# A change to a kernel

A Trainium2 kernel in raw Bass. Each change is traced through the code before it is run; then its result is given, and at the end why.

## The inputs

From the reference program:

~~~python
kernel_name = 'mk_seq_postln_d2_jaxref_r8_4bf7a7'
~~~

The reference program's inputs, by name, type and shape:

~~~text
L0_attn_x: float32 [4, 512, 128]
L0_attn_wq: float32 [1024, 128]
L0_attn_w_kv_down: float32 [64, 128]
L0_attn_w_k_up: float32 [1024, 64]
L0_attn_w_v_up: float32 [1024, 64]
L0_attn_wo: float32 [128, 1024]
L0_ffn_keys: float32 [16, 128]
L0_ffn_w1: float32 [16, 512, 128]
L0_ffn_b1: float32 [16, 512]
L0_ffn_w2: float32 [16, 128, 512]
L0_ffn_b2: float32 [16, 128]
L0_ffn_rw: float32 [16, 128]
L0_ffn_rb: float32 [16]
L1_attn_Wq: float32 [128, 128]
L1_attn_Wk: float32 [128, 128]
L1_attn_Wv: float32 [128, 128]
L1_ffn_wqkv: float32 [2, 128, 1536]
L1_ffn_q_scale: float32 [2, 64]
L1_ffn_k_scale: float32 [2, 64]
L1_ffn_wo: float32 [2, 512, 128]
L1_ffn_ln_g: float32 [2, 128]
L1_ffn_ln_b: float32 [2, 128]
L1_ffn_w1: float32 [2, 128, 682]
L1_ffn_b1: float32 [2, 682]
L1_ffn_w2: float32 [2, 341, 128]
L1_ffn_b2: float32 [2, 128]
~~~

## The kernel

This version passes the check below. Parts that the changes do not touch are left out, as marked.

~~~python
from collections import namedtuple
from contextlib import ExitStack
import numpy as np
import concourse.bass as bass
from concourse import mybir
ALU = mybir.AluOpType
ACT = mybir.ActivationFunctionType
AX = mybir.AxisListType
F32 = mybir.dt.float32
BF16 = mybir.dt.bfloat16
F32R = mybir.dt.float32r
I32 = mybir.dt.int32
U32 = mybir.dt.uint32
P = 128
NB = 4
S = 512
D = 128
TPB = S // P
NT = NB * TPB
EPS = 1e-5
HD0 = 64
NP0 = 8
# ... lines 23 to 25 left out
NE = 16
FF = 512
FB = FF // P
TOPK = 4
PADID = NB * S * TOPK
# ... lines 31 to 36 stand in the diff
NH1 = 16
# ... lines 38 to 49 left out
class Preloaded:
    def __init__(self, nc, ctx, io):
        self.loads = []
        def tile(name, shape, dt=F32):
            return ctx.enter_context(nc.sbuf_tensor("pre_" + name, shape, dt))
        def load(dst, src):
            self.loads.append((dst, src))
# ... lines 57 to 85 left out
def wait_past(eng, sem, count):
    if not isinstance(count, int) or count > 0:
        eng.wait_ge(sem, count)
class HeadTiles:
    def __init__(self, nc, ctx):
        def sb(name, shape, dt=F32):
            return ctx.enter_context(nc.sbuf_tensor("a_" + name, shape, dt))
# ... lines 93 to 115 left out
def front(nc, ctx, io, keep, heads, y):
    def sb(name, shape, dt=F32):
        return ctx.enter_context(nc.sbuf_tensor("m_" + name, shape, dt, side="right"))
    def sem(name):
        return nc.alloc_semaphore("a_" + name)
    ps = keep["ps"]
# ... lines 122 to 124 left out
    x, xT, ident = keep["x"], keep["xT"], keep["ident"]
    first, head = keep["first"], keep["head"]
# ... lines 127 to 133 left out
    y_d = nc.dram_tensor("m_y_d", (NB * S * TOPK + 2 * NE * P, D), F32).ap()
# ... lines 135 to 137 left out
    rows = sb("rows", [P, TPB, TOPK, ROW])
    xr = sb("xr", [P, RING, ROW])
    yo = sb("yo", [P, RING, D])
    xgT = sb("xgT", [P, 2, P])
# ... lines 142 to 148 stand in the diff
    stats = sb("stats", [P, 2, NT, 6])
    mv = sb("mv", [P, 2, NT, 2])
    var = sb("var", [P, 2, NT])
    rstd = sb("rstd", [P, 2, NT])
    nmean = sb("nmean", [P, 2, NT])
    nbias = sb("nbias", [P, 2, NT])
# ... lines 155 to 162 left out
    gates = sb("gates", [P, NT, NE])
    gatesT = sb("gatesT", [NE, S])
    sel = sb("sel", [P, TPB, NE])
    seen = sb("seen", [P, TPB + 1, NE])
    pos = sb("pos", [P, TPB, NE])
# ... lines 168 to 179 stand in the diff
    k_ld = sem("k_ld")
# ... lines 181 to 184 left out
    route_ld = sem("route_ld")
    head_ld = sem("head_ld")
# ... lines 187 to 213 left out
    consts = sem("consts")
# ... lines 215 to 220 left out
    rstd_done = sem("rstd_done")
# ... lines 222 to 241 left out
    tab_step = sem("tab_step")
# ... lines 243 to 246 left out
    gT_ev = sem("gT_ev")
    b2_mm = sem("b2_mm")
    b2_add = sem("b2_add")
    w1_ld = [sem(f"w1_ld{k}") for k in range(WRING)]
    xr_ld = [sem(f"xr_ld{k}") for k in range(RING)]
    y_sent = [sem(f"y_sent{k}") for k in range(RING)]
# ... lines 253 to 257 left out
    down_ev = sem("down_ev")
    y_ld = [sem(f"y_ld{b}") for b in range(NB)]
    sum_step = sem("sum_step")
    sum_done = sem("sum_done")
    fin_norm = sem("fin_norm")
# ... lines 263 to 273 stand in the diff
        return (TPB - p) * P
    def score_ps(n, p, j):
        return ps[:, 1 + (NU * n + 2 * p + j) % 3, :]
    def tiles(b):
        return slice(b * TPB, (b + 1) * TPB)
    def routed(n):
# ... lines 280 to 285 stand in the diff
    def table_at(j, c):
        k, i = part_of(j)
        return tab_row[0:1, k, 2 * i + c:2 * i + c + 1]
    def xg_ps(j):
# ... lines 290 to 297 stand in the diff
    def _(sp):
        def load(dst, src, done):
            sp.dma_start(dst, src).then_inc(done, 16)
        def load_later(dst, src):
            sp.dma_start(dst, src).then_inc(o_ld, 16)
# ... lines 303 to 310 left out
        load(cmask[:, :], io["cmask"], const_ld)
        load(identb[:, :], io["identb"], const_ld)
        load(xT[:, 1:NB, :], io["xT"][:, S:NB * S].rearrange("c (b n) -> c b n", b=NB - 1), lat_ld)
        load_later(wv[:, :, :], io["wv"].rearrange("(h q) l -> q h l", q=P))
# ... lines 315 to 324 stand in the diff
        for e in range(NE):
            load(rows_d[e * NT * P:(e + 1) * NT * P, :].rearrange("(t p) c -> t (p c)", p=P),
                 io["pad"][e:e + 1, :].broadcast_to([NT, P * ROW]), fill_ld)
        load(rows_d[NE * NT * P:(NE * NT + NE) * P, :].rearrange("(e p) c -> e (p c)", p=P), io["pad"][NE:2 * NE, :], fill_ld)
        load(y_d[0:NT * TOPK * P, :].rearrange("(t p) d -> t p d", p=P), io["zeros"].broadcast_to([NT * TOPK, P, D]),
             fill_ld)
        def ids_in(b):
            if b:
                sp.wait_ge(sent, 16 * TPB * TOPK * b)
            with nc.allow_non_contiguous_dma(reason="one number a row"):
                load(rows[:, :, :, D:D + 1], io["ids"][:, tiles(b), :, None], id_ld)
# ... lines 336 to 358 left out
        sp.wait_ge(fill_ld, 16 * NFILL)
        sp.wait_ge(tab_ld[0], 16)
        for j in range(AHEAD):
# ... lines 362 to 379 stand in the diff
                sp.wait_ge(tab_ld[2], 16)
            if j + AHEAD < NTILE:
# ... lines 382 to 392 stand in the diff
    @block.gpsimd
    def _(pool):
        nc.gpsimd.memset(ones[:, :], 1.0).then_inc(consts, 1)
# ... lines 396 to 406 left out
        def deviation(i, b):
# ... lines 408 to 428 left out
        def send(b, first, last):
# ... lines 430 to 446 left out
        def send_out(j):
            pool.wait_ge(down_ev, j + 1)
            nc.gpsimd.indirect_dma_start(
                out=y_d, out_offset=bass.IndirectOffsetOnAxis(ap=xr[:, j % RING, D:D + 1].bitcast(U32), axis=0),
                in_=yo[:, j % RING, :], in_offset=None).then_inc(y_sent[j % RING], 16)
        rope_sum(0, 0)
        rope_sum(0, 1)
        nc.gpsimd.memset(eps[:, :], EPS).then_inc(consts, 1)
# ... lines 455 to 463 stand in the diff
                rope_sum(n + 1, 0)
# ... lines 465 to 480 left out
        send(LASTB - 1, 6, 11)
# ... lines 482 to 494 stand in the diff
        nc.scalar.activation(wqk[:, :, P:2 * P], ps[:, 2:4, :].rearrange("p a (h n) -> p (a h) n", n=P),
                             ACT.Copy).then_inc(set_ev, 1)
        def copy_qkT(n, w):
            act.wait_ge(qkT_mm, 2 * n + w + 1)
            nc.scalar.activation(qkT[:, n % 2, w, :], qk_ps, ACT.Copy).then_inc(qkT_ev, 1)
        def exp(n, p, j):
# ... lines 501 to 504 left out
            nc.scalar.activation(prob[:, u % 4, 0:width(p)], score_ps(n, p, j)[:, 0:width(p)], ACT.Exp,
                                 bias=negmax[:, u:u + 1], scale=-1.0,
# ... lines 507 to 514 left out
        def normalise(b, i):
# ... lines 516 to 518 left out
            nc.scalar.activation(x[:, t, :], x[:, t, :], ACT.Identity, scale=rstd[:, 0, t:t + 1],
                                 bias=nbias[:, 0, t:t + 1]).then_inc(norm_done, 1)
        def copy_xT(b):
            act.wait_ge(turn_mm, b + 1)
            nc.scalar.activation(xT[:, b, :], m_ps, ACT.Copy).then_inc(turn_ev, 1)
        def exp_top(b):
            act.wait_ge(top_sub, b + 1)
            nc.scalar.activation(tope[:, :, :], tops[:, :, :], ACT.Exp).then_inc(top_exp, 1)
# ... lines 527 to 547 stand in the diff
        copy_qkT(0, 0)
# ... lines 549 to 592 left out
        for j in range(NTILE):
            gelus(j)
# ... lines 595 to 618 stand in the diff
        dve.wait_ge(q_ld, 32)
        nc.vector.tensor_scalar(wqk[:, 0, 0:P], wqk[:, 0, 0:P], SCALE, None, ALU.mult).then_inc(wq_scaled, 1)
        nc.vector.tensor_scalar(wqk[:, 1:NP0, 0:P], wqk[:, 1:NP0, 0:P], SCALE, None, ALU.mult
                                ).then_inc(wq_scaled, 1)
        dve.wait_ge(rope_ld, 32)
        def rope(n, w):
            h = HD0 // 2
            src = qk_ps.rearrange("p (t g d) -> p t g d", t=TPB, d=HD0)
# ... lines 627 to 654 left out
        def add_y(n):
            dve.wait_ge(y_mm, n + 1)
            wait_past(dve, y_add, n)
            ts = tiles(n // NP0)
            nc.vector.tensor_tensor(x[:, ts, :], m_ps.rearrange("p (t d) -> p t d", d=D), x[:, ts, :],
                                    ALU.add).then_inc(y_add, 1)
# ... lines 661 to 672 stand in the diff
                ins = nc.vector.bn_aggr(mv[:, i, t, :], stats[:, i, t, :])
            ins.then_inc(mv_done, 1)
        def route_bias():
            dve.wait_ge(sq_mm, 1)
            nc.vector.tensor_tensor(rbias[:, :], rb[:, :], ps[:, 7, 0:NE], ALU.subtract).then_inc(bias_done, 1)
        def take_logits(b):
            dve.wait_ge(lg_mm, b + 1)
            dve.wait_ge(bias_done, 1)
            nc.vector.tensor_tensor(logits[:, :, :], m_ps[:, 0:TPB * NE].rearrange("p (t e) -> p t e", e=NE),
                                    rbias[:, None, :].broadcast_to([P, TPB, NE]), ALU.add).then_inc(lg_ev, 1)
        def tops_of(b):
            dve.wait_ge(lg_ev, b + 1)
            for t in range(TPB):
                nc.vector.max(top[:, t, :], logits[:, t, :]).then_inc(top_done, 1)
# ... lines 687 to 692 stand in the diff
            nc.vector.tensor_copy(topf[:, :, :], topi[:, :, 0:TOPK]).then_inc(topf_done, 1)
        def choose(b):
            done = 7 * b
            dve.wait_ge(topf_done, b + 1)
            nc.vector.tensor_tensor(hit[:, :, :, :], topf[:, :, :, None].broadcast_to([P, TPB, TOPK, NE]),
                                    iota[:, None, None, :].broadcast_to([P, TPB, TOPK, NE]), ALU.is_equal
                                    ).then_inc(pick_step, 1)
# ... lines 700 to 710 stand in the diff
                                        ).then_inc(pick_step, 1)
        def weights(b):
            done = 3 * b
# ... lines 714 to 722 left out
        def spread_gates(b):
            dve.wait_ge(gate_step, 3 * (b + 1))
            nc.vector.tensor_tensor(hitw[:, :, :, :], hit[:, :, :, :],
                                    rows[:, :, :, D + 1:D + 2].broadcast_to([P, TPB, TOPK, NE]), ALU.mult
                                    ).then_inc(wide_step, 1)
            dve.wait_ge(wide_step, b + 1)
            nc.vector.tensor_reduce(gates[:, tiles(b), :], hitw[:, :, :, :].rearrange("p t k e -> p t e k"), AX.X,
                                    ALU.add).then_inc(gates_done, 1)
# ... lines 731 to 735 left out
        def slots(b):
# ... lines 737 to 741 left out
            nc.vector.tensor_reduce(slotf[:, :, :], hitp[:, :, :, :], AX.X, ALU.add).then_inc(slot_step, 1)
# ... lines 743 to 797 stand in the diff
            nc.vector.tensor_tensor(x[:, tiles(b), :], m_ps.rearrange("p (t d) -> p t d", d=D), x[:, tiles(b), :],
                                    ALU.add).then_inc(b2_add, 1)
# ... lines 800 to 803 left out
        def weigh(j):
            dve.wait_ge(down_mm, j + 1)
            if j >= RING:
# ... lines 807 to 822 stand in the diff
        for n in range(NI):
# ... lines 824 to 851 left out
            if b >= 0:
                if h == 1:
# ... lines 854 to 861 stand in the diff
                if h == 7:
# ... lines 863 to 870 stand in the diff
# ... lines 871 to 876 left out
        moments(0, LASTB)
        for j in range(NTILE):
# ... lines 879 to 919 stand in the diff
    def _(pe):
        def project(n, w):
# ... lines 922 to 1005 left out
        def value_weights():
# ... lines 1007 to 1012 left out
# ... lines 1013 to 1019 stand in the diff
            pe.wait_ge(norm_done, TPB * (b + 1))
            pe.wait_ge(y_add, NP0 * (b + 1) + 2 if b < LASTB else NI)
# ... lines 1022 to 1040 left out
                             ).then_inc(rank_mm, 1)
# ... lines 1042 to 1053 stand in the diff
            ins.then_inc(b2_mm, 1)
        def turn_rows(j):
            pe.wait_ge(xr_ld[j % RING], 16 * (j // RING + 1))
# ... lines 1057 to 1074 left out
        def down(j):
# ... lines 1076 to 1082 left out
            else:
                pe.wait_ge(down_ev, j - 1)
            pe.wait_ge(gelu_done, FB * (j + 1))
            for f in range(FB):
                ins = nc.tensor.matmul(down_ps(j), hid[:, j % 2, f, :],
# ... lines 1088 to 1104 stand in the diff
        pe.wait_ge(wq_scaled, 1)
        project(0, 0)
# ... lines 1107 to 1170 left out
        for j in range(NTILE):
            if j + 2 < NTILE:
                turn_rows(j + 2)
# ... lines 1174 to 1209 stand in the diff
    def __init__(self, nc, ctx, keep):
        self.nc, self.keep, self.ps = nc, keep, keep["ps"]
        def sb(name, shape, dt=F32):
            return ctx.enter_context(nc.sbuf_tensor("c_sb_" + name, shape, dt))
# ... lines 1214 to 1225 left out
        self.st_done = sem("st_done")
# ... lines 1227 to 1229 left out
        self.sh_mm = sem("sh_mm")
# ... lines 1231 to 1237 stand in the diff
        first = self.keep["first"]
        if m and w:
            pe.wait_ge(self.st_done, 3)
        self.nc.tensor.matmul(self.product(m, w), (first.wq, first.wk)[w][:, m * P:(m + 1) * P],
                              self.keep["xT"][:, 0, :], start=True, stop=True).then_inc(self.qk_mm, 1)
    def max_scores(self, pe, k):
# ... lines 1244 to 1260 left out
    def leading(self, act, m, w):
        act.wait_ge(self.qk_mm, 2 * m + w + 1)
        if m:
            act.wait_ge(self.st_done, w + 1)
        c = 2 * w * NB
        self.nc.scalar.activation(self.lead[:, w, :], self.product(m, w), ACT.Copy,
                                  scale=self.keep["first"].rot[:, c:c + 1]).then_inc(self.lead_ev, 1)
# ... lines 1268 to 1270 left out
    def remain(self, dve, m, w):
        dve.wait_ge(self.lead_ev, 2 * m + w + 1)
        c = (2 * w + 1) * NB
        self.nc.vector.scalar_tensor_tensor(self.st[:, w, m, :], self.product(m, w), self.keep["first"].rot[:, c:c + 1],
                                            self.lead[:, w, :], ALU.mult, ALU.subtract).then_inc(self.st_done, 1)
    def maxima(self, dve, k):
        g = 2 * (k % 2)
        dve.wait_ge(self.max_mm, 2 * k + 2)
        self.nc.vector.tensor_reduce(self.negmax[:, 0, k // 2, g:g + 2],
                                     self.ps[:, self.bank(k, 0):self.bank(k, 0) + 2, :], AX.X, ALU.max, negate=True
                                     ).then_inc(self.max_done, 2)
# ... lines 1282 to 1288 left out
def attention1(nc, keep, tiles):
    def sb(name, shape, dt=F32):
        return tiles.tile("c_sb_" + name, shape, dt)
    def sem(name):
        return nc.alloc_semaphore("c_" + name)
    ps = keep["ps"]
# ... lines 1295 to 1297 left out
    head = keep["head"]
    lead, st, negmax, shp, shT, oneb = head.lead, head.st, head.negmax, head.shp, head.shT, head.oneb
    qk_mm, lead_ev, st_done = head.qk_mm, head.lead_ev, head.st_done
# ... lines 1301 to 1316 left out
    x, xT, xs, ident = keep["x"], keep["xT"], keep["xT_full"], keep["ident"]
# ... lines 1318 to 1333 left out
    rstd_done = sem("rstd_done")
# ... lines 1335 to 1342 left out
    AHEAD = 11
# ... lines 1344 to 1355 left out
        last = turn - 1
# ... lines 1357 to 1392 left out
        def deviation(b):
            t = slice(b * TPB, (b + 1) * TPB)
            pool.wait_ge(mv_done, b + 1)
            nc.gpsimd.tensor_tensor(n_var[:, t], n_mv[:, t, 1], eps[:, :], ALU.add).then_inc(var_done, 1)
            pool.wait_ge(var_done, b + 1)
            nc.gpsimd.tensor_tensor(n_rstd[:, t], n_var[:, t], neg_half[:, :], ALU.pow).then_inc(rstd_done, 1)
# ... lines 1399 to 1417 left out
        def leading(m, w):
            act.wait_ge(qk_mm, 2 * m + w + 1)
            act.wait_ge(st_done, 2 * m + w - 1)
            c = 2 * w * NB + m // QUADS
            nc.scalar.activation(lead[:, w, :], m_ps, ACT.Copy, scale=rot[:, c:c + 1]).then_inc(lead_ev, 1)
# ... lines 1423 to 1488 left out
        def remain(m, w):
            dve.wait_ge(lead_ev, 2 * m + w + 1)
            if m >= 4:
                dve.wait_ge(e_mm, 2 * NUNIT * (m - 3))
            c = (2 * w + 1) * NB + m // QUADS
            nc.vector.scalar_tensor_tensor(st[:, w, m % 4, :], m_ps, rot[:, c:c + 1], lead[:, w, :],
                                           ALU.mult, ALU.subtract).then_inc(st_done, 1)
# ... lines 1496 to 1592 left out
        def project(m, w):
            b, q = m // QUADS, m % QUADS
            pe.wait_ge(st_done, 2 * m + w)
            if m >= 5 and w == 0:
                pe.wait_ge(att_done, m - 4)
            nc.tensor.matmul(m_ps, (wq, wk)[w][:, q * P:(q + 1) * P], xT[:, b, :],
                             start=True, stop=True).then_inc(qk_mm, 1)
# ... lines 1600 to 1732 left out
    def tile(self, name, shape, dt=F32):
        if name not in self.known:
            self.known[name] = self.ctx.enter_context(self.nc.sbuf_tensor(name, shape, dt))
        return self.known[name]
# ... lines 1737 to 1775 left out
    def sb(name, shape):
        return tiles.tile("l_sb_" + name, shape)
    def sem(name):
        return nc.alloc_semaphore(f"l{layer}_" + name)
    ps = keep["ps"]
# ... lines 1781 to 1811 left out
    x, xs, ident = keep["x"], keep["xT_full"], keep["ident"]
# ... lines 1813 to 2251 left out
    def sb(name, shape):
        return tiles.tile("g_sb_" + name, shape)
    def sem(name):
        return nc.alloc_semaphore(f"g{layer}_" + name)
    ps = keep["ps"]
# ... lines 2257 to 2262 left out
    rstd = sb("rstd", [P, NT])
# ... lines 2264 to 2269 left out
    x, x3, ident = keep["x"], keep["x3"], keep["ident"]
# ... lines 2271 to 2282 left out
    rstd_done = sem("rstd_done")
# ... lines 2284 to 2311 left out
        def deviation(b):
            t = slice(b * TPB, (b + 1) * TPB)
            pool.wait_ge(mv_done, b + 1)
            nc.gpsimd.tensor_tensor(var[:, t], mv[:, t, 1], eps[:, :], ALU.add).then_inc(var_done, 1)
            pool.wait_ge(var_done, b + 1)
            nc.gpsimd.tensor_tensor(rstd[:, t], var[:, t], neg_half[:, :], ALU.pow).then_inc(rstd_done, 1)
# ... lines 2318 to 2563 left out
    tiles = Tiles(nc, ctx)
# ... lines 2565 to 2652 left out
def program(nc, io, out):
    with ExitStack() as ctx:
        def tile(name, shape, dt=F32):
            return ctx.enter_context(nc.sbuf_tensor("keep_" + name, shape, dt))
        ps = ctx.enter_context(nc.psum_tensor("ps", [P, 8, 512], F32))
# ... lines 2658 to 2662 left out
        with nc.cleanup_on_exit(), ExitStack() as shared:
# ... lines 2664 to 2673 left out
            keep["x3"] = shared.enter_context(nc.sbuf_tensor("keep_x3", [P, NT, D], F32))
# ... lines 2675 to 2681 left out
def shape_constants():
# ... lines 2683 to 2685 left out
    c["ident"] = np.eye(P, dtype=f32)
# ... lines 2687 to 2693 stand in the diff
    c["ids"] = (token[:, :, None] * TOPK + np.arange(TOPK)).astype(np.int32).view(f32)
    pad = np.zeros((2 * NE, P, ROW), np.int32)
    pad[:, :, D] = PADID + np.arange(2 * NE * P).reshape(2 * NE, P)
# ... lines 2697 to 2712 left out
    scale = (base[None, :] ** power[:, None]).astype(f32)
    scale = np.concatenate([scale, scale], 1)
# ... lines 2715 to 2762 left out
    io = {name: nc.dram_tensor(name, a.shape, mybir.dt.from_np(a.dtype), kind="ExternalInput").ap()
          for name, a in arrays.items()}
# ... lines 2765 to 2768 left out
~~~

## The check

Each version is built for the chip and then run in the instruction-level simulator with its race detector on. The run must end, and the outputs must be finite and agree with the reference within bounds. A version can fail by a data race, a semaphore race, a deadlock, NaN or inf, wrong values, a read of memory that it has not written, or a refusal by the build. The simulator fills memory that was never written with NaN and refuses most reads of bytes that still belong to an earlier tile.

## Change 1, to the kernel above

~~~diff
--- before.py
+++ after.py
@@ -31,6 +31,7 @@
 NTILE = (NB * S * TOPK - NE) // P + NE
 PARTS = (16, 16, NTILE - 32)
 AHEAD = 4
+CLASSES = 3
 ROW = D + 2
 RING = 12
 WRING = 4
@@ -142,7 +143,6 @@
     hid = sb("hid", [P, 2, FB, P])
     ones = sb("ones", [P, P])
     before = sb("before", [P, P])
-    upto = sb("upto", [P, NE, NE])
     tile_no = sb("tile_no", [P, 2])
     iota, region, keysT, rwT, rb = (sb(n, [P, NE]) for n in ("iota", "region", "keysT", "rwT", "rb"))
     b2 = sb("b2", [NE, D])
@@ -168,12 +168,20 @@
     slotf = sb("slotf", [P, TPB, TOPK])
     slot = sb("slot", [P, TPB, TOPK], U32)
     count = sb("count", [P, 2, NE])
-    t_int = sb("t_int", [P, 2, NE], I32)
-    t_n, t_sum, t_past, t_skip, t_left, t_done, t_here, t_from, t_use = (
-        sb(n, [P, NE]) for n in ("t_n", "t_sum", "t_past", "t_skip", "t_left", "t_done", "t_here", "t_from", "t_use"))
-    t_mul = sb("t_mul", [P, NE, NE])
-    t_e, t_x, t_a, t_i = (sb(n, [P, 1]) for n in ("t_e", "t_x", "t_a", "t_i"))
+    t_int = sb("t_int", [P, 2, 2, NE], I32)
+    t_tiles = sb("t_tiles", [P, 2, NE])
+    t_bound = sb("t_bound", [P, CLASSES, NE])
+    t_lim = sb("t_lim", [P, CLASSES + 1, NE])
+    t_scan = sb("t_scan", [P, 2, 2 * NE + CLASSES * NE])
+    t_left, t_past, t_skip, t_base, t_here, t_from, t_same, t_use = (
+        sb(n, [P, CLASSES * NE]) for n in ("t_left", "t_past", "t_skip", "t_base", "t_here", "t_from", "t_same",
+                                           "t_use"))
+    t_sum, t_done = (sb(n, [P, NE]) for n in ("t_sum", "t_done"))
+    t_g, t_x, t_a, t_i, t_over = (sb(n, [P, 1]) for n in ("t_g", "t_x", "t_a", "t_i", "t_over"))
     t_out = sb("t_out", [P, 2])
+    place = sb("place", [P, CLASSES * NE])
+    expert = sb("expert", [P, CLASSES * NE])
+    segment = sb("segment", [P, CLASSES * NE])
     tab = sb("tab", [P, len(PARTS), 2], I32)
     tab_row = sb("tab_row", [1, len(PARTS), 2 * P], I32)
     q_ld = sem("q_ld")
@@ -263,11 +271,12 @@
     fin_mm = sem("fin_mm")
     fin_ev = sem("fin_ev")
     NLATER = 3
-    NROUTE = 9
+    NROUTE = 11
     NFILL = NE + 2
     NI = NP0 * NB
     SCALE = HD0 ** -0.5
-    GATE_TILE = (20, 23, 26, 29)
+    GATE_TILE = (20, 25, 30, 35)
+    SPAN = CLASSES * NE
     LASTB = NB - 1
     block = ctx.enter_context(nc.Block())
     def width(p):
@@ -280,6 +289,8 @@
         return n // NP0 - 1, n % NP0
     def first_of(k):
         return sum(PARTS[:k])
+    BACK = (first_of(2) + NE, first_of(2) + NE, first_of(2) + ((NB - 1) * S * TOPK - NE) // P + NE - first_of(2))
+    FETCH = (BACK[0] + 8, BACK[0] + 12, BACK[2] + 8)
     def part_of(j):
         k = max(k for k in range(len(PARTS)) if j >= first_of(k))
         return k, j - first_of(k)
@@ -290,8 +301,7 @@
         return ps[:, 5 * (j % 2), 0:P]
     def up_ps(j, f):
         return ps[:, 1 + j % 2, f * P:(f + 1) * P]
-    def sum_ps(b):
-        return ps[:, 5 + 2 * ((b + 1) % 2), :]
+    sum_ps = ps[:, 5, :]
     def down_ps(j):
         return ps[:, 3 + j % 2, 0:P]
     @block.sync
@@ -315,10 +325,9 @@
         load_later(woT[:, :, :], io["woT"].rearrange("(h q) n -> q h n", q=P))
         load_later(x[:, :, :], io["x"])
         for dst, src in ((keysT, "keysT"), (rwT, "rwT"), (iota, "iota"), (region, "region"), (b2, "b2"),
-                         (before, "before"), (tile_no, "tile_no")):
+                         (before, "before"), (tile_no, "tile_no"), (place, "place"), (expert, "expert"), (segment, "segment")):
             load(dst[:, :], io[src], route_ld)
         load(rb[:, :], io["rb"].broadcast_to([P, NE]), route_ld)
-        load(upto[:, :, :], io["upto"], route_ld)
         for dst, src in ((first.wq, "c_wqT"), (first.wk, "c_wkT"), (first.wv, "c_wvT"), (first.rot, "c_rot")):
             load(dst[:, :], io[src], head_ld)
         load(w2[:, :, :], io["w2T"], w2_ld)
@@ -362,18 +371,24 @@
             fetch_rows(j)
         for j in range(WRING):
             fetch_w1(j)
+        def load_parts(b, t):
+            sp.dma_start(y[:, b, t, :, :], y_d[b * S * TOPK:(b + 1) * S * TOPK, :]
+                         .rearrange("(t p k) d -> t p k d", p=P, k=TOPK)[t]).then_inc(y_ld[b], 16)
+        def tiles_back(n):
+            for k in range(RING):
+                sp.wait_ge(y_sent[k], 16 * ((n - 1 - k) // RING + 1))
         for j in range(NTILE):
-            if j == 2:
+            if j == 8:
                 table_out(1)
-            if j == 4:
+            if j == 9:
+                ids_in(LASTB)
+            if j == 10:
                 table_in(1)
-            if j == 6:
-                ids_in(LASTB)
             if j + AHEAD == first_of(1):
                 sp.wait_ge(tab_ld[1], 16)
-            if j + AHEAD == first_of(2) - 6:
+            if j == 20:
                 table_out(2)
-            if j + AHEAD == first_of(2) - 3:
+            if j == 23:
                 table_in(2)
             if j + AHEAD == first_of(2):
                 sp.wait_ge(sent, 16 * TPB * TOPK * NB)
@@ -382,11 +397,14 @@
                 fetch_rows(j + AHEAD)
             if WRING <= j:
                 fetch_w1(j)
-        for k in range(RING):
-            sp.wait_ge(y_sent[k], 16 * ((NTILE - 1 - k) // RING + 1))
-        for b in range(NB):
-            sp.dma_start(y[:, b, :, :, :], y_d[b * S * TOPK:(b + 1) * S * TOPK, :]
-                         .rearrange("(t p k) d -> p t k d", p=P, k=TOPK)).then_inc(y_ld[b], 16)
+            for b in range(LASTB):
+                if j == BACK[b] + 8:
+                    tiles_back(BACK[b])
+                if 0 <= j - FETCH[b] < TPB:
+                    load_parts(b, j - FETCH[b])
+        tiles_back(NTILE)
+        for t in range(TPB):
+            load_parts(LASTB, t)
         for dst, src in keep["pre"].loads:
             sp.dma_start(dst, src).then_inc(pre_ld, 16)
         sp.wait_ge(pre_ld, 16 * len(keep["pre"].loads))
@@ -455,9 +473,11 @@
         nc.gpsimd.memset(neg_half[:, :], -0.5).then_inc(consts, 1)
         nc.gpsimd.memset(neg_one[:, :], -1.0).then_inc(consts, 1)
         nc.gpsimd.memset(t_done[:, :], 0.0).then_inc(consts, 1)
+        nc.gpsimd.memset(t_scan[:, :, :], 0.0).then_inc(consts, 1)
+        nc.gpsimd.memset(t_lim[:, :, :], 0.0).then_inc(consts, 1)
         nc.gpsimd.memset(head.shp[:, :, :, :], 0.0).then_inc(head.shp_zero, 1)
         nc.gpsimd.memset(head.oneb[:, :], 1.0).then_inc(head.ones_set, 1)
-        pool.wait_ge(consts, 5)
+        pool.wait_ge(consts, 7)
         for n in range(NI):
             b, h = routed(n)
             if n + 1 < NI:
@@ -482,13 +502,17 @@
         deviation(0, LASTB)
         send(LASTB - 1, 11, TPB * TOPK)
         for j in range(NTILE):
-            if j == 4:
+            if j == 3:
                 copy_rows(LASTB, range(TPB))
             send_out(j)
-            if 12 <= j < 20:
-                send(LASTB, 2 * (j - 12), 2 * (j - 12) + 2)
+            if 12 <= j < 18:
+                send(LASTB, 3 * (j - 12), min(3 * (j - 12) + 3, TPB * TOPK))
+            for b in range(LASTB):
+                if j == FETCH[b] + 10:
+                    deviation(1, b)
         for b in range(NB):
-            deviation(1, b)
+            if FETCH[b] + 10 >= NTILE if b < LASTB else True:
+                deviation(1, b)
     @block.scalar
     def _(act):
         act.wait_ge(set_mm, 1)
@@ -527,21 +551,20 @@
         def copy_gates(b):
             act.wait_ge(gT_mm, b + 1)
             wait_past(act, b2_mm, b)
-            nc.scalar.activation(gatesT[:, :], ps[0:NE, 7, :], ACT.Copy).then_inc(gT_ev, 1)
+            nc.scalar.activation(gatesT[:, :], ps[0:NE, 6, :], ACT.Copy).then_inc(gT_ev, 1)
         def gelus(j):
             act.wait_ge(up_mm, j + 1)
             wait_past(act, down_mm, j - 1)
             for f in range(FB):
                 nc.scalar.activation(hid[:, j % 2, f, :], up_ps(j, f), ACT.Gelu,
                                      bias=w1[:, j % WRING, FF + f:FF + f + 1]).then_inc(gelu_done, 1)
-        def finish_norm(b):
-            act.wait_ge(rstd_done, 2 * (NB + b + 1))
-            for t in range(TPB):
-                n = b * TPB + t
-                src = sum_ps(b)[:, t * P:(t + 1) * P] if b else x[:, n, :]
-                ins = nc.scalar.activation(x[:, n, :], src, ACT.Identity, scale=rstd[:, 1, n:n + 1],
-                                           bias=nbias[:, 1, n:n + 1])
-            ins.then_inc(fin_norm, 1)
+        def finish_norm(b, t):
+            if t == 0:
+                act.wait_ge(rstd_done, 2 * (NB + b + 1))
+            n = b * TPB + t
+            src = sum_ps[:, t * P:(t + 1) * P] if b == LASTB else x[:, n, :]
+            nc.scalar.activation(x[:, n, :], src, ACT.Identity, scale=rstd[:, 1, n:n + 1],
+                                 bias=nbias[:, 1, n:n + 1]).then_inc(fin_norm, 1)
         def copy_fin(b):
             act.wait_ge(fin_mm, b + 1)
             nc.scalar.activation(xT[:, b, :], ps[:, 6, :], ACT.Copy).then_inc(fin_ev, 1)
@@ -595,24 +618,29 @@
             if j == 1:
                 for i in range(TPB):
                     normalise(LASTB, i)
-            if j == 4:
+            if j == 3:
                 copy_xT(LASTB)
-            if j == 8:
+            if j == 6:
                 exp_top(LASTB)
-            if j in GATE_TILE:
-                copy_gates(GATE_TILE.index(j))
-        finish_norm(0)
-        copy_fin(0)
-        head.leading(act, 0, 0)
-        head.leading(act, 0, 1)
+            if j - 1 in GATE_TILE:
+                copy_gates(GATE_TILE.index(j - 1))
+            for b in range(2):
+                if 0 <= j - FETCH[b] - 12 < TPB:
+                    finish_norm(b, j - FETCH[b] - 12)
+                if j == FETCH[b] + 18 + b:
+                    copy_fin(b)
+            if j == FETCH[0] + 20:
+                head.leading(act, 0, 0)
+            if j == FETCH[0] + 21:
+                head.leading(act, 0, 1)
+        if FETCH[1] + 19 >= NTILE:
+            copy_fin(1)
         head.leading(act, 1, 0)
-        finish_norm(1)
-        copy_fin(1)
         head.leading(act, 1, 1)
-        finish_norm(2)
-        copy_fin(2)
-        finish_norm(3)
-        copy_fin(3)
+        for b in range(2, NB):
+            for t in range(TPB):
+                finish_norm(b, t)
+            copy_fin(b)
         head.copy_shift(act)
     @block.vector
     def _(dve):
@@ -661,12 +689,12 @@
         def moments(i, b):
             if i == 0:
                 dve.wait_ge(y_add, NP0 * (b + 1))
-            elif b == 0:
-                dve.wait_ge(sum_step, 3)
+            elif b < LASTB:
+                dve.wait_ge(sum_step, 3 * (b + 1))
             else:
-                dve.wait_ge(sum_done, b)
+                dve.wait_ge(sum_done, 1)
             for t in range(TPB):
-                src = sum_ps(b)[:, t * P:(t + 1) * P] if i and b else x[:, b * TPB + t, :]
+                src = sum_ps[:, t * P:(t + 1) * P] if i and b == LASTB else x[:, b * TPB + t, :]
                 nc.vector.bn_stats(stats[:, i, b * TPB + t, :], src).then_inc(stats_done, 1)
             dve.wait_ge(stats_done, TPB * (NB * i + b + 1))
             for t in range(b * TPB, (b + 1) * TPB):
@@ -687,6 +715,7 @@
             dve.wait_ge(top_done, TPB * (b + 1))
             nc.vector.tensor_tensor(tops[:, :, :], top[:, :, 0:TOPK], top[:, :, 0:1].broadcast_to([P, TPB, TOPK]),
                                     ALU.subtract).then_inc(top_sub, 1)
+        def places_of(b):
             for t in range(TPB):
                 nc.vector.max_index(topi[:, t, :], top[:, t, :], logits[:, t, :]).then_inc(topi_done, 1)
             dve.wait_ge(topi_done, TPB * (b + 1))
@@ -700,11 +729,13 @@
             if b:
                 nc.vector.tensor_copy(seen[:, 0, :], seen[:, TPB, :]).then_inc(pick_step, 1)
             else:
-                dve.wait_ge(consts, 5)
+                dve.wait_ge(consts, 7)
                 nc.vector.tensor_copy(seen[:, 0, :], t_done[:, :]).then_inc(pick_step, 1)
             dve.wait_ge(pick_step, done + 1)
             nc.vector.tensor_reduce(sel[:, :, :], hit[:, :, :, :].rearrange("p t k e -> p t e k"), AX.X, ALU.add
                                     ).then_inc(pick_step, 1)
+        def tally(b):
+            done = 7 * b
             for t in range(TPB):
                 dve.wait_ge(pick_step, done + 3 + t)
                 nc.vector.tensor_tensor(seen[:, t + 1, :], seen[:, t, :], sel[:, t, :], ALU.add
@@ -743,55 +774,96 @@
             dve.wait_ge(slot_step, 3 * b + 3)
             nc.vector.tensor_copy(slot[:, :, :], slotf[:, :, :]).then_inc(slot_done, 1)
         def count_tiles(k):
-            last = k == len(PARTS) - 1
-            n = 21 * k
+            n = 40 * k
             dve.wait_ge(rank_ev, k + 2)
-            nc.vector.tensor_scalar(t_int[:, 0, :], count[:, (k + 1) % 2, :], float(P - 1 if last else 0), None, ALU.add
+            for i, more in enumerate((P - 1, 0)):
+                nc.vector.tensor_scalar(t_int[:, 0, i, :], count[:, (k + 1) % 2, :], float(more), None, ALU.add
+                                        ).then_inc(tab_step, 1)
+            dve.wait_ge(tab_step, n + 2)
+            nc.vector.tensor_scalar(t_int[:, 1, :, :], t_int[:, 0, :, :], 7, None, ALU.arith_shift_right
                                     ).then_inc(tab_step, 1)
-            dve.wait_ge(tab_step, n + 1)
-            nc.vector.tensor_scalar(t_int[:, 1, :], t_int[:, 0, :], 7, None, ALU.arith_shift_right
+            dve.wait_ge(tab_step, n + 3)
+            nc.vector.tensor_copy(t_tiles[:, :, :], t_int[:, 1, :, :]).then_inc(tab_step, 1)
+            dve.wait_ge(tab_step, n + 4)
+            nc.vector.tensor_copy(t_bound[:, k, :], t_tiles[:, 0, :]).then_inc(tab_step, 1)
+        def limits(k):
+            n = 40 * k
+            dve.wait_ge(tab_step, n + 5)
+            if k == 0:
+                nc.vector.tensor_copy(t_lim[:, 1, :], t_tiles[:, 1, :]).then_inc(tab_step, 1)
+                nc.vector.tensor_copy(t_lim[:, 0, :], t_done[:, :]).then_inc(tab_step, 1)
+            if k == 1:
+                nc.vector.tensor_tensor(t_lim[:, 1, :], t_bound[:, 0, :], t_tiles[:, 1, :], ALU.min
+                                        ).then_inc(tab_step, 1)
+                nc.vector.tensor_copy(t_lim[:, 2, :], t_tiles[:, 1, :]).then_inc(tab_step, 1)
+            if k == 2:
+                nc.vector.tensor_copy(t_lim[:, 1:4, :], t_bound[:, :, :]).then_inc(tab_step, 1)
+                nc.vector.tensor_copy(t_lim[:, 0, :], t_done[:, :]).then_inc(tab_step, 1)
+            dve.wait_ge(tab_step, n + 7)
+            nc.vector.tensor_tensor(t_lim[:, 0:k + 2, :], t_lim[:, 0:k + 2, :],
+                                    t_done[:, None, :].broadcast_to([P, k + 2, NE]), ALU.max).then_inc(tab_step, 1)
+            dve.wait_ge(tab_step, n + 8)
+            left = t_left[:, 0:(k + 1) * NE].rearrange("p (c e) -> p c e", e=NE)
+            nc.vector.tensor_tensor(left, t_lim[:, 1:k + 2, :], t_lim[:, 0:k + 1, :], ALU.subtract
                                     ).then_inc(tab_step, 1)
-            dve.wait_ge(tab_step, n + 2)
-            nc.vector.tensor_copy(t_n[:, :], t_int[:, 1, :]).then_inc(tab_step, 1)
-            dve.wait_ge(tab_step, n + 3)
-            nc.vector.tensor_tensor(t_left[:, :], t_n[:, :], t_done[:, :], ALU.subtract).then_inc(tab_step, 1)
-            dve.wait_ge(tab_step, n + 4)
-            nc.vector.tensor_tensor(t_mul[:, :, :], upto[:, :, :], t_left[:, None, :].broadcast_to([P, NE, NE]),
-                                    ALU.mult).then_inc(tab_step, 1)
-            dve.wait_ge(tab_step, n + 5)
-            nc.vector.tensor_reduce(t_sum[:, :], t_mul[:, :, :], AX.X, ALU.add).then_inc(tab_step, 1)
+            nc.vector.tensor_tensor(t_base[:, 0:(k + 1) * NE], place[:, 0:(k + 1) * NE],
+                                    t_lim[:, 0:k + 1, :].rearrange("p c e -> p (c e)"), ALU.add).then_inc(tab_step, 1)
+            dve.wait_ge(tab_step, n + 10)
+            nc.vector.tensor_copy(t_scan[:, 0, 2 * NE:2 * NE + (k + 1) * NE], t_left[:, 0:(k + 1) * NE]
+                                  ).then_inc(tab_step, 1)
+        def scan(k):
+            n = 40 * k + 11
+            w = (k + 1) * NE
+            for i in range(6):
+                dve.wait_ge(tab_step, n + i)
+                nc.vector.tensor_tensor(t_scan[:, (i + 1) % 2, 2 * NE:2 * NE + w], t_scan[:, i % 2, 2 * NE:2 * NE + w],
+                                        t_scan[:, i % 2, 2 * NE - 2 ** i:2 * NE - 2 ** i + w], ALU.add
+                                        ).then_inc(tab_step, 1)
         def place_tiles(k):
-            last = k == len(PARTS) - 1
-            n = 21 * k
-            dve.wait_ge(tab_step, n + 6)
-            nc.vector.tensor_scalar(t_past[:, :], t_sum[:, :], tile_no[:, 0:1], None, ALU.is_le).then_inc(tab_step, 1)
-            dve.wait_ge(tab_step, n + 7)
-            nc.vector.tensor_reduce(t_e[:, :], t_past[:, :], AX.X, ALU.add).then_inc(tab_step, 1)
-            nc.vector.tensor_tensor(t_skip[:, :], t_past[:, :], t_left[:, :], ALU.mult).then_inc(tab_step, 1)
-            dve.wait_ge(tab_step, n + 9)
-            nc.vector.tensor_reduce(t_x[:, :], t_skip[:, :], AX.X, ALU.add).then_inc(tab_step, 1)
-            nc.vector.tensor_scalar(t_here[:, :], iota[:, :], t_e[:, 0:1], None, ALU.is_equal).then_inc(tab_step, 1)
-            dve.wait_ge(tab_step, n + 11)
+            n = 40 * k
+            w = (k + 1) * NE
+            upto = t_scan[:, 0, 2 * NE:2 * NE + w]
+            dve.wait_ge(tab_step, n + 17)
+            nc.vector.tensor_scalar(t_past[:, 0:w], upto, tile_no[:, 0:1], None, ALU.is_le).then_inc(tab_step, 1)
+            dve.wait_ge(tab_step, n + 18)
+            nc.vector.tensor_reduce(t_g[:, :], t_past[:, 0:w], AX.X, ALU.add).then_inc(tab_step, 1)
+            nc.vector.tensor_tensor(t_skip[:, 0:w], t_past[:, 0:w], t_left[:, 0:w], ALU.mult).then_inc(tab_step, 1)
+            dve.wait_ge(tab_step, n + 20)
+            nc.vector.tensor_reduce(t_x[:, :], t_skip[:, 0:w], AX.X, ALU.add).then_inc(tab_step, 1)
+            nc.vector.tensor_scalar(t_here[:, 0:w], segment[:, 0:w], t_g[:, 0:1], None, ALU.is_equal
+                                    ).then_inc(tab_step, 1)
+            nc.vector.tensor_scalar(t_over[:, :], t_g[:, :], float(w), float(NE * NT), ALU.is_ge, ALU.mult
+                                    ).then_inc(tab_step, 1)
+        def write_table(k):
+            n = 40 * k
+            w = (k + 1) * NE
+            dve.wait_ge(tab_step, n + 23)
+            nc.vector.tensor_tensor(t_from[:, 0:w], t_here[:, 0:w], t_base[:, 0:w], ALU.mult).then_inc(tab_step, 1)
+            nc.vector.tensor_tensor(t_same[:, 0:w], t_here[:, 0:w], expert[:, 0:w], ALU.mult).then_inc(tab_step, 1)
             nc.vector.tensor_tensor(t_i[:, :], tile_no[:, 0:1], t_x[:, :], ALU.subtract).then_inc(tab_step, 1)
-            nc.vector.tensor_tensor(t_from[:, :], t_here[:, :], t_done[:, :], ALU.mult).then_inc(tab_step, 1)
-            dve.wait_ge(tab_step, n + 13)
-            nc.vector.scalar_tensor_tensor(t_out[:, 1:2], t_e[:, :], float(NT), t_i[:, :], ALU.mult, ALU.add
-                                           ).then_inc(tab_step, 1)
-            nc.vector.tensor_reduce(t_a[:, :], t_from[:, :], AX.X, ALU.add).then_inc(tab_step, 1)
-            nc.vector.tensor_scalar(t_out[:, 0:1], t_e[:, :], float(NE - 1), None, ALU.min).then_inc(tab_step, 1)
-            dve.wait_ge(tab_step, n + 16)
-            nc.vector.tensor_tensor(t_out[:, 1:2], t_out[:, 1:2], t_a[:, :], ALU.add).then_inc(tab_step, 1)
-            dve.wait_ge(tab_step, n + 17)
+            dve.wait_ge(tab_step, n + 26)
+            nc.vector.tensor_reduce(t_a[:, :], t_from[:, 0:w], AX.X, ALU.add).then_inc(tab_step, 1)
+            nc.vector.tensor_reduce(t_out[:, 0:1], t_same[:, 0:w], AX.X, ALU.add).then_inc(tab_step, 1)
+            nc.vector.tensor_tensor(t_i[:, :], t_i[:, :], t_over[:, :], ALU.add).then_inc(tab_step, 1)
+            dve.wait_ge(tab_step, n + 29)
+            nc.vector.tensor_tensor(t_out[:, 1:2], t_i[:, :], t_a[:, :], ALU.add).then_inc(tab_step, 1)
+            dve.wait_ge(tab_step, n + 30)
             nc.vector.tensor_copy(tab[:, k, :], t_out[:, :]).then_inc(tab_done, 1)
-            if not last:
-                nc.vector.tensor_tensor(t_use[:, :], t_left[:, :], t_sum[:, :], ALU.subtract).then_inc(tab_step, 1)
-                dve.wait_ge(tab_step, n + 18)
-                nc.vector.tensor_scalar(t_use[:, :], t_use[:, :], float(PARTS[k]), 0.0, ALU.add, ALU.max
-                                        ).then_inc(tab_step, 1)
-                dve.wait_ge(tab_step, n + 19)
-                nc.vector.tensor_tensor(t_use[:, :], t_use[:, :], t_left[:, :], ALU.min).then_inc(tab_step, 1)
-                dve.wait_ge(tab_step, n + 20)
-                nc.vector.tensor_tensor(t_done[:, :], t_done[:, :], t_use[:, :], ALU.add).then_inc(tab_step, 1)
+        def mark_used(k):
+            n = 40 * k
+            w = (k + 1) * NE
+            nc.vector.tensor_tensor(t_use[:, 0:w], t_left[:, 0:w], t_scan[:, 0, 2 * NE:2 * NE + w], ALU.subtract
+                                    ).then_inc(tab_step, 1)
+            dve.wait_ge(tab_step, n + 31)
+            nc.vector.tensor_scalar(t_use[:, 0:w], t_use[:, 0:w], float(PARTS[k]), 0.0, ALU.add, ALU.max
+                                    ).then_inc(tab_step, 1)
+            dve.wait_ge(tab_step, n + 32)
+            nc.vector.tensor_tensor(t_use[:, 0:w], t_use[:, 0:w], t_left[:, 0:w], ALU.min).then_inc(tab_step, 1)
+            dve.wait_ge(tab_step, n + 33)
+            nc.vector.tensor_reduce(t_sum[:, :], t_use[:, 0:w].rearrange("p (c e) -> p e c", e=NE), AX.X, ALU.add
+                                    ).then_inc(tab_step, 1)
+            dve.wait_ge(tab_step, n + 34)
+            nc.vector.tensor_tensor(t_done[:, :], t_done[:, :], t_sum[:, :], ALU.add).then_inc(tab_step, 6)
         def add_b2(b):
             dve.wait_ge(b2_mm, b + 1)
             dve.wait_ge(rows_done, TPB * (b + 1))
@@ -807,16 +879,20 @@
                 dve.wait_ge(y_sent[j % RING], 16 * (j // RING))
             nc.vector.tensor_scalar(yo[:, j % RING, :], down_ps(j), xr[:, j % RING, D + 1:D + 2], None, ALU.mult
                                     ).then_inc(down_ev, 1)
-        def add_parts():
-            dve.wait_ge(y_ld[0], 16)
-            nc.vector.tensor_tensor(y[:, 0, :, 0:2, :], y[:, 0, :, 0:2, :], y[:, 0, :, 2:4, :], ALU.add
-                                    ).then_inc(sum_step, 1)
-            dve.wait_ge(sum_step, 1)
-            nc.vector.tensor_tensor(y[:, 0, :, 0, :], y[:, 0, :, 0, :], y[:, 0, :, 1, :], ALU.add
-                                    ).then_inc(sum_step, 1)
-            dve.wait_ge(sum_step, 2)
-            nc.vector.tensor_tensor(x[:, tiles(0), :], x[:, tiles(0), :], y[:, 0, :, 0, :], ALU.add
-                                    ).then_inc(sum_step, 1)
+        def add_parts(b, i):
+            if i == 0:
+                dve.wait_ge(y_ld[b], 16 * TPB)
+                nc.vector.tensor_tensor(y[:, b, :, 0:2, :], y[:, b, :, 0:2, :], y[:, b, :, 2:4, :], ALU.add
+                                        ).then_inc(sum_step, 1)
+            if i == 1:
+                dve.wait_ge(sum_step, 3 * b + 1)
+                nc.vector.tensor_tensor(y[:, b, :, 0, :], y[:, b, :, 0, :], y[:, b, :, 1, :], ALU.add
+                                        ).then_inc(sum_step, 1)
+            if i == 2:
+                dve.wait_ge(sum_step, 3 * b + 2)
+                dve.wait_ge(b2_add, b + 1)
+                nc.vector.tensor_tensor(x[:, tiles(b), :], x[:, tiles(b), :], y[:, b, :, 0, :], ALU.add
+                                        ).then_inc(sum_step, 1)
         rope(0, 0)
         rope(0, 1)
         dve.wait_ge(o_ld, 16 * NLATER)
@@ -854,8 +930,10 @@
                     moments(0, b)
                 if h == 4:
                     tops_of(b)
+                    places_of(b)
                 if h == 5:
                     choose(b)
+                    tally(b)
                 if h == 6:
                     weights(b)
                     slots(b)
@@ -863,8 +941,13 @@
                     spread_gates(b)
             if n == 3 * NP0:
                 count_tiles(0)
+                limits(0)
             if n == 3 * NP0 + 2:
+                scan(0)
+            if n == 3 * NP0 + 3:
                 place_tiles(0)
+                write_table(0)
+                mark_used(0)
             copy_pT(n, 2)
             if n:
                 add_y(n - 1)
@@ -879,41 +962,63 @@
             if j + 2 < NTILE:
                 copy_xg(j + 2)
             weigh(j)
-            if j == 0:
+            if j == 1:
                 count_tiles(1)
+            if j == 2:
+                limits(1)
+            if j == 3:
+                scan(1)
+            if j == 4:
                 place_tiles(1)
-            if j == 6:
+            if j == 5:
                 take_logits(LASTB)
                 tops_of(LASTB)
+            if j == 6:
+                write_table(1)
             if j == 7:
+                places_of(LASTB)
+            if j == 8:
                 choose(LASTB)
-            if j == 8:
+            if j == 9:
+                tally(LASTB)
                 weights(LASTB)
-            if j == 9:
-                spread_gates(LASTB)
-            if j == 10:
+            if j == 11:
                 take_ranks(LASTB)
                 slots(LASTB)
             if j == 12:
+                mark_used(1)
+            if j == 13:
                 count_tiles(2)
+            if j == 14:
+                limits(2)
+            if j == 15:
+                scan(2)
+            if j == 16:
                 place_tiles(2)
-            if j - 3 in GATE_TILE:
-                add_b2(GATE_TILE.index(j - 3))
-        add_parts()
-        moments(1, 0)
-        moments(1, 1)
-        dve.wait_ge(head_ld, 64)
-        head.remain(dve, 0, 0)
-        head.remain(dve, 0, 1)
+            if j == 17:
+                write_table(2)
+            if j == 18:
+                spread_gates(LASTB)
+            if j - 4 in GATE_TILE:
+                add_b2(GATE_TILE.index(j - 4))
+            for b in range(2):
+                if 0 <= j - FETCH[b] - 7 < 3:
+                    add_parts(b, j - FETCH[b] - 7)
+                if j == FETCH[b] + 10:
+                    moments(1, b)
+            if j == FETCH[0] + 21:
+                head.remain(dve, 0, 0)
+            if j == FETCH[0] + 22:
+                head.remain(dve, 0, 1)
         head.remain(dve, 1, 0)
-        head.maxima(dve, 0)
-        head.maxima(dve, 1)
+        for i in range(3):
+            add_parts(2, i)
         moments(1, 2)
         head.remain(dve, 1, 1)
-        head.maxima(dve, 2)
-        head.maxima(dve, 3)
+        for k in range(6):
+            head.maxima(dve, k)
         moments(1, 3)
-        for k in range(4, 8):
+        for k in range(6, 8):
             head.maxima(dve, k)
         head.shift(dve)
     @block.tensor
@@ -1013,7 +1118,7 @@
             ins.then_inc(set_mm, 1)
         def route_norms():
             pe.wait_ge(route_step, 3)
-            pe.wait_ge(consts, 5)
+            pe.wait_ge(consts, 7)
             pe.wait_ge(y_add, 3)
             nc.tensor.matmul(ps[:, 7, 0:NE], ones[:, :], keys_sq[:, :], start=True, stop=True).then_inc(sq_mm, 1)
         def turn(b):
@@ -1042,12 +1147,13 @@
         def turn_gates(b):
             pe.wait_ge(rank_ev, NB)
             pe.wait_ge(gates_done, b + 1)
-            wait_past(pe, b2_add, b)
+            wait_past(pe, gT_ev, b)
             for t in range(TPB):
-                ins = nc.tensor.transpose(ps[0:NE, 7, t * P:(t + 1) * P], gates[:, b * TPB + t, :], ident[:, :])
+                ins = nc.tensor.transpose(ps[0:NE, 6, t * P:(t + 1) * P], gates[:, b * TPB + t, :], ident[:, :])
             ins.then_inc(gT_mm, 1)
         def biases(b):
             pe.wait_ge(gT_ev, b + 1)
+            wait_past(pe, b2_add, b)
             for t in range(TPB):
                 ins = nc.tensor.matmul(m_ps[:, t * P:(t + 1) * P], gatesT[:, t * P:(t + 1) * P], b2[:, :],
                                        start=True, stop=True)
@@ -1088,17 +1194,21 @@
                                        w2[:, bass.ds(e * FB + f, 1), :].rearrange("p a d -> p (a d)"),
                                        start=(f == 0), stop=(f == FB - 1))
             ins.then_inc(down_mm, 1)
-        def add_parts(b):
-            pe.wait_ge(y_ld[b], 16)
-            if b == 3:
-                pe.wait_ge(fin_norm, 2)
-            for k in range(TOPK):
-                nc.tensor.matmul(sum_ps(b), ident[:, :], y[:, b, :, k, :], start=(k == 0), stop=False)
-            nc.tensor.matmul(sum_ps(b), ident[:, :], x[:, tiles(b), :], start=False, stop=True).then_inc(sum_done, 1)
+        def add_parts():
+            for t in range(TPB):
+                pe.wait_ge(y_ld[LASTB], 16 * TPB)
+                for k in range(TOPK):
+                    nc.tensor.matmul(sum_ps[:, t * P:(t + 1) * P], ident[:, :], y[:, LASTB, t, k, :], start=(k == 0),
+                                     stop=False)
+                ins = nc.tensor.matmul(sum_ps[:, t * P:(t + 1) * P], ident[:, :], x[:, LASTB * TPB + t, :], start=False,
+                                       stop=True)
+            ins.then_inc(sum_done, 1)
         def turn_fin(b):
-            pe.wait_ge(fin_norm, b + 1)
+            pe.wait_ge(fin_norm, TPB * (b + 1))
             if b:
                 pe.wait_ge(fin_ev, b)
+            if b == 1:
+                pe.wait_ge(head.st_done, 2)
             for t in range(TPB):
                 ins = nc.tensor.transpose(ps[:, 6, t * P:(t + 1) * P], x[:, b * TPB + t, :], ident[:, :])
             ins.then_inc(fin_mm, 1)
@@ -1174,36 +1284,35 @@
             if j + 1 < NTILE:
                 up(j + 1)
             down(j)
-            if j == 3:
+            if j == 2:
                 turn(LASTB)
-            if j == 5:
+            if j == 4:
                 route(LASTB)
-            if j == 9:
+            if j == 10:
                 ranks(LASTB)
             if j in GATE_TILE:
                 turn_gates(GATE_TILE.index(j))
-            if j - 2 in GATE_TILE:
-                biases(GATE_TILE.index(j - 2))
-        pe.wait_ge(head_ld, 64)
-        add_parts(1)
-        turn_fin(0)
-        pe.wait_ge(fin_ev, 1)
-        head.project(pe, 0, 0)
-        head.project(pe, 0, 1)
+            if j - 3 in GATE_TILE:
+                biases(GATE_TILE.index(j - 3))
+            if j == FETCH[0] + 17:
+                turn_fin(0)
+            if j == FETCH[0] + 18:
+                pe.wait_ge(head_ld, 64)
+                pe.wait_ge(b2_add, NB)
+                pe.wait_ge(fin_ev, 1)
+                head.project(pe, 0, 0)
+            if j == FETCH[0] + 19:
+                head.project(pe, 0, 1)
+        pe.wait_ge(down_ev, NTILE)
         head.project(pe, 1, 0)
-        add_parts(2)
-        head.max_scores(pe, 0)
-        head.max_scores(pe, 1)
         turn_fin(1)
         head.project(pe, 1, 1)
-        head.max_scores(pe, 2)
-        head.max_scores(pe, 3)
-        add_parts(3)
-        head.max_scores(pe, 4)
-        head.max_scores(pe, 5)
+        for k in range(4):
+            head.max_scores(pe, k)
         turn_fin(2)
-        head.max_scores(pe, 6)
-        head.max_scores(pe, 7)
+        add_parts()
+        for k in range(4, 8):
+            head.max_scores(pe, k)
         turn_fin(3)
         head.turn_shift(pe)
 class Head:
@@ -1231,7 +1340,7 @@
         self.sh_ev = sem("sh_ev")
         self.shT_ps = self.ps[:, 4, :].bitcast(BF16)[:, 0:S]
     def product(self, m, w):
-        return self.ps[:, 4 if m else w, :]
+        return self.ps[:, 4 if m else 6 + w, :]
     def bank(self, k, i):
         return (0 if k % 2 else 2) + i
     def project(self, pe, m, w):
@@ -2687,7 +2796,9 @@
     c["identb"] = np.eye(P).astype(bf16)
     c["iota"] = np.tile(np.arange(NE, dtype=f32), (P, 1))
     c["region"] = np.tile(np.arange(NE, dtype=f32) * NT * P, (P, 1))
-    c["upto"] = np.tile(np.tri(NE, dtype=f32).reshape(1, NE, NE), (P, 1, 1))
+    c["place"] = np.tile(np.arange(NE, dtype=f32) * NT, (P, CLASSES))
+    c["expert"] = np.tile(np.arange(NE, dtype=f32), (P, CLASSES))
+    c["segment"] = np.tile(np.arange(CLASSES * NE, dtype=f32), (P, 1))
     c["before"] = np.triu(np.ones((P, P), f32), 1)
     c["tile_no"] = np.stack([np.arange(P), np.arange(P)], 1).astype(f32)
     token = np.arange(NT)[None, :] * P + np.arange(P)[:, None]
~~~

### Trace

1. The diff, hunk by hunk.
- `CLASSES = 3`. `upto` and `t_mul` go. `t_bound`, `t_lim`, `t_scan` [P,2,80], 48-wide `t_*` tiles, `place`, `expert` and `segment` arrive.
- `NROUTE` 9→11. `GATE_TILE` becomes (20,25,30,35). `BACK` and `FETCH` are new. `sum_ps` is bank 5 only.
- SP: table exchanges move. `y` is loaded in 16 DMAs, 12 of them inside the tile loop.
- Pool: two memsets, `consts` 5→7, sends three at a time, deviations in the loop.
- ACT: gates read from bank 6; `finish_norm` per tile; `copy_fin(0)` and two `leading` calls in the loop.
- DVE: table code rewritten on `tab_step` with 40 a part; routing split; `add_parts(b, i)`; early moments and remains.
- PE: gate transposes in bank 6; sum for the last block only; `turn_fin(0)` and `project(0, *)` in the loop.
- `product(0, w)` moves from banks 0,1 to 6,7. Constants replaced.

2. Constants. NTILE = 8176//128 + 16 = 79 and PARTS = (16,16,47). `first_of(2)` = 32. BACK = (48, 48, 32 + 47 + 16 − 32 = 63), FETCH = (56, 60, 71). Route loads are ten in the list plus `rb`, 11, equal to NROUTE. Memsets on `consts`: `ones`, `eps`, `neg_half`, `neg_one`, `t_done`, `t_scan`, `t_lim`, 7. Every printed wait is 7.

3. `tab_step`, with n = 40k. `count_tiles` reaches 2, 3, 4, 5. `limits` adds two (7), the max (8), left and base (10), scan copy (11). `scan` waits 11+i and ends at 17. `place_tiles` gives 18, 19, 20, 21, 22, 23. `write_table` gives 26, 29, 30. `mark_used` gives 31, 32, 33, 34, then `then_inc(tab_step, 6)` makes 40. Part 2 has no `mark_used`, and nothing follows it. Each operand's producer is at or below the count waited for: `t_left` (9) under the wait for 10, `t_x` (21) under 23, `t_out[:, 0:1]` (28) under 30.

4. Scan bounds. At k = 2, w = 48 and i = 5: source 32−32 = 0 to 48, destination 32 to 80. Six doublings cover 64 ≥ 48. The first 32 columns of both halves are zero from the memset and never rewritten. The result is in half (5+1)%2 = 0, which `place_tiles` and `mark_used` read. `mark_used(1)` at j=12 precedes `limits(2)` at j=14, so `t_left` and `t_scan` still belong to part 1.

5. Is `t_lim[:, 0, :]` right at k = 1, where it is not written? It holds the old `t_done` (0), and the max with the current `t_done` restores it. Rows rise: min(bound0, tiles1) ≤ tiles1. At k = 2 the ceilings rise with the cumulative counts.

6. Do tiles past the total stay in range? `t_over` adds 256 and `t_i` counts from 0. At least 64−32 = 32 real tiles remain in part 2, so at most 15 extra, against 16 spare regions. `t_base` and `expert` contribute 0 there. Parts 0 and 1 have at least 17 and 33 full tiles for cumulative needs of 16 and 32, so they have no extras.

7. Can a `y_d` read meet a scatter still in flight? SP reads block 0 after `tiles_back(48)`. Rows of blocks 0 and 1 lie in tiles below bound0, whose sum is at most 47. Part 1 takes min(bound0, tiles1) first. If that sum exceeds 32, at most 15 remain; otherwise only one partial tile per expert, at most 16. Part 2 begins with class 0, so all are sent before tile 48. Block 2: bound1 sums to at most 63 and the first 32 tiles are among them, so 63 holds. Later scatters hit other rows or pad rows. For k = 11, `tiles_back(48)` waits 16·(36//12+1) = 64, four sends (11, 23, 35, 47). `weigh(j)` waits for the previous send in its slot before writing `yo`, so two sends on one `y_sent` are not in flight together.

8. `y_ld[b]` gets four DMAs on one semaphore. The Trainium skill's DMA page warns that intermediate values say nothing about which bytes landed; both readers wait for the full `16 * TPB` = 64.

9. Progress. SP at j=8 needs the part-1 table, written by DVE at j=6. SP has already fetched rows to 11 and `w1` to 7; PE at j=6 needs only row tile 8 and `w1` 7. SP at j=20 needs DVE j=17, likewise met. DVE at j=63 waits for loads SP issues at 56 to 59; iteration 59 needs at most tile 51's slot freed. DVE at j=67 needs loads of 60 to 63, also reachable.

10. Gates. Transposes write bank 6 after `gT_ev` b; `turn_gates` also keeps `rank_ev` NB. `biases` writes `m_ps` after `b2_add` b. ACT copies at 21, PE biases at 23, DVE adds at 24. The definition of `m_ps` is left out. Bank 7 is suggested by the old `b2_add` wait before writing bank 7 for the gates.

11. Early finish. DVE adds at 63–65 and takes moments at 66; Pool deviates at 66; ACT normalises at 68–71; PE `turn_fin(0)` at 73 wants `fin_norm` 4. `biases(3)` has already waited for `gT_ev` 4, so bank 6 is free. ACT `copy_fin(0)` at 74 needs up(74), issued by PE in iteration 73. PE at 74 waits `fin_ev` 1 and `b2_add` 4, then projects to bank 6, at 75 to bank 7. `leading` is at 76 and 77, `remain` at 77 and 78. Block 1's copy falls at 60+19 = 79, outside the loop, and the `>= NTILE` line issues it once. Pool's b = 2 case is 81, also after the loop.

12. The removed DVE wait on `head_ld`: does `remain` read `rot` unguarded? PE waits `head_ld` 64 before `qk_mm`, ACT waits `qk_mm`, and DVE waits `lead_ev`. Closed.

13. The tail. PE `down_ev` NTILE frees banks 0–5: gelu reads precede down, and copies precede up. `turn_fin(1)` waits `st_done` 2, freeing bank 6 from `remain(0,0)`. ACT `copy_fin(1)` precedes `leading(1,0)`; PE issues `turn_fin(1)` before `project(1,1)`, which needs `st_done` 3. No cycle. DVE reaches `moments(1,2)` before the maxima. `moments(1,3)` needs `sum_done` 1, issued before scores 4–7, and maxima 4 and 5 precede it, so scores 6 and 7 can go on. The inner waits of `max_scores` are left out.

14. Bank 5 holds four groups one after another in separate columns. A later start clears bits, not finished data, by the Trainium skill's PSUM page. `x` of block 3 is settled by `b2_add` NB.

15. Routing split: `pick_step` is still 3 in `choose` and 4 in `tally`. PE `ranks` at j=10 follows DVE j=9. Sends are 3·5+1 = 16 by j=17, before the wait at SP j=28. `gates` for block 3 come at 18, before 35.

16. Weighing. No fault is found in the printed lines. The riskiest new access is the read of `y_d` beside live scatters, closed by `tiles_back(BACK[b])` and the class order of step 7. Where `y` lies in SBUF, and any unprinted wait on `consts`, are left out. The forecast is a pass.

Verdict before the run: it passes the check (chance of passing: 77 in 100).

### Result

The version passed the check. It also gave the right result on a Trainium2 chip.

## Why change 1 passed

A near version failed with a data race:

~~~text
PsumBankConflict: PSUM bank conflict (core 0): PE WRITE(ps) and the earlier DVE READ(ps) both use PSUM bank 4, partitions 0-31, and nothing orders them: the earlier instruction is DVE instruction #1361 and engine PE is only synchronized with DVE instructions through #1360.
[cut]
~~~

From that version to this one:

~~~diff
--- before.py
+++ after.py
@@ -1304,4 +1304,5 @@
             if j == FETCH[0] + 19:
                 head.project(pe, 0, 1)
+        pe.wait_ge(down_ev, NTILE)
         head.project(pe, 1, 0)
         turn_fin(1)
~~~

The tail of PE is the tightest place. `down_ps(j)` puts odd tiles in bank 4, so tile 77 lands there, and `head.project(pe, 1, 0)` writes the same bank through `4 if m else 6 + w`. Before that write DVE must have finished `weigh(77)`, which raises `down_ev` to 78. The last `down` is tile 78; its `pe.wait_ge(down_ev, j - 1)` covers only 77 increments, through `weigh(76)`. `project` waits for `st_done` only when `m and w`, so it adds nothing here. The line `pe.wait_ge(down_ev, NTILE)` waits for 79.

The near version lacks that line. Its message names bank 4, a PE write, the earlier DVE read #1361, and synchronisation only through #1360. The read is likely `weigh(77)` and #1360 likely `weigh(76)`.

In the kernel before the change, PE began its tail with a wait on `head_ld` and then `add_parts(1)`, which waits on `y_ld[1]`. SP issued that load only after every `y_sent`, and Pool sends tile j only after `down_ev` j + 1. Moving the sums of blocks 1 and 2 to DVE, and leaving the last block's sum on PE behind `head.project(pe, 1, 0)`, removed that chain from in front of the bank 4 write. The rule comes from the message and from the Trainium skill's PSUM page: accesses by two engines to one bank and quadrant must be kept apart by a semaphore.

The trace in hindsight. The forecast was right. Step 13 decided it: "PE `down_ev` NTILE frees banks 0–5". It gave the right line but did not show that the last `down` wait stops at 77, and step 16 ranked the `y_d` read as riskiest instead. Step 9 is false in "iteration 59 needs at most tile 51's slot freed": 51 is the `xr` slot of tile 63, but `fetch_w1(59)` reuses the slot of tile 55 in a ring of 4. The load is still reachable. The inner waits of `max_scores`, the place of `y` in SBUF, unprinted waits on `consts` and the definition of `m_ps` rested on left-out lines; the pass shows no fault there for this input and simulator run, and the chip result was also right.

To carry over. When a change takes work off the front of an engine's tail, list the waits that went with it, and check that the next write to each PSUM bank still waits for the last read of that bank in the loop, not just for the count the final iteration needed.
